# A change to a kernel

A Trainium2 kernel in raw Bass. Each change is traced through the code before it is run; then its result is given, and at the end why.

## The inputs

From the reference program:

~~~python
kernel_name = 'mk_decoder_postln_d2_seqx_r2_49fa31'
~~~

The reference program's inputs, by name, type and shape:

~~~text
x: float32 [2, 2048, 512]
ctx_1024: float32 [2, 77, 512]
L0_attn_A: float32 [512, 16, 16]
L0_attn_Bp: float32 [512, 16]
L0_attn_Cp: float32 [512, 16]
L0_attn_Dp: float32 [512]
L0_attn_Wg: float32 [512, 512]
L0_attn_bg: float32 [512]
L0_attn_gamma: float32 [512]
L0_attn_beta: float32 [512]
L0_xattn_Wk: float32 [512, 512]
L0_xattn_Wv: float32 [512, 512]
L0_xattn_bv: float32 [512]
L0_xattn_Wq: float32 [512, 512]
L0_xattn_bq: float32 [512]
L0_xattn_Wo: float32 [512, 512]
L0_xattn_bo: float32 [512]
L0_ffn_w_gate: float32 [1536, 512]
L0_ffn_w_up: float32 [1536, 512]
L0_ffn_w_down: float32 [512, 1536]
L1_attn_in_proj_w: float32 [2048, 512]
L1_attn_conv_w: float32 [1024, 1, 4]
L1_attn_conv_b: float32 [1024]
L1_attn_x_proj_w: float32 [33, 1024]
L1_attn_dt_proj_w: float32 [1024, 1]
L1_attn_dt_proj_b: float32 [1024]
L1_attn_A_log: float32 [16]
L1_attn_D: float32 [1024]
L1_attn_out_proj_w: float32 [512, 1024]
L1_attn_ln_g: float32 [1024]
L1_attn_ln_b: float32 [1024]
L1_xattn_Wq: float32 [512, 512]
L1_xattn_bq: float32 [512]
L1_xattn_Wk: float32 [512, 512]
L1_xattn_bk: float32 [512]
L1_xattn_Wv: float32 [512, 512]
L1_xattn_bv: float32 [512]
L1_xattn_Wo: float32 [512, 512]
L1_xattn_bo: float32 [512]
L1_ffn_rhs: float32 [512, 512]
~~~

## The kernel

This version passes the check below. Parts that the changes do not touch are left out, as marked.

~~~python
from contextlib import ExitStack
import numpy as np
import concourse.bass as bass
from concourse import mybir
ALU = mybir.AluOpType
ACT = mybir.ActivationFunctionType
AX = mybir.AxisListType
F32 = mybir.dt.float32
BF16 = mybir.dt.bfloat16
I16 = mybir.dt.int16
B, L, D = 2, 2048, 512
T = B * L
P = 128
KD = D // P
LC = 77
N0 = 16
CH = 8
G = D // CH
# ... lines 19 to 29 left out
        self.nc, self.ctx, self.stage, self.sems, self.free = nc, ctx, stage, [], {}
# ... lines 31 to 34 left out
        for i, sem in enumerate(self.sems):
# ... lines 36 to 41 left out
    def sb(self, name, shape, dt=F32):
        return self.ctx.enter_context(self.nc.sbuf_tensor(f"{self.stage}_{name}", shape, dt))
    def ps(self, name, shape, dt=F32):
        return self.ctx.enter_context(self.nc.psum_tensor(f"{self.stage}_{name}", shape, dt))
    def sem(self, name, free=0):
        self.sems.append(self.nc.alloc_semaphore(name=f"{self.stage}_{name}"))
        if free:
            self.free[self.sems[-1].name] = free
        return self.sems[-1]
# ... lines 51 to 55 left out
def front_stage(nc, x_t, wg_t, bg, xgp, ac_pk, b_pk, dp_pk, e0, mask, ident, keep, hp_d, ctx_t, cw, ffn_w, ffn_t):
    HB = G // GB
    NS = 4
    NI = HB // NS
    NT = 512
# ... lines 61 to 67 left out
    with ExitStack() as ctx:
        s = Scope(nc, ctx, "gp")
        msk, idn = s.sb("msk", [P, P]), s.sb("idn", [P, P])
# ... lines 71 to 97 left out
        cst, zset, out_d, h_tr, h_te, h_ok, pads, ones = [s.sem(n) for n in ("cst", "zset", "out_d", "h_tr", "h_te", "h_ok", "pads", "ones")]
        w_in, x_in = s.sem("w_in"), [s.sem("x_in0"), s.sem("x_in1")]
        mm, gated, prod, stored = s.sem("mm"), s.sem("gated"), s.sem("prod"), s.sem("stored")
# ... lines 101 to 106 left out
        fmx, fsk, fiv, f1, f2, f3, ftr, fev = [s.sem(n) for n in ("fmx", "fsk", "fiv", "f1", "f2", "f3", "ftr", "fev")]
# ... lines 108 to 219 left out
        def _(pe):
# ... lines 221 to 232 left out
            def turn_weights(j, o):
                n = j // 3
                pe.wait_ge(f3, 1 + n + 1)
                for k in range(4):
                    cols = slice((j % 3 * 4 + k) * P, (j % 3 * 4 + k + 1) * P)
# ... lines 238 to 301 left out
        def _(act):
# ... lines 303 to 320 left out
            def store_weights(j, o):
# ... lines 322 to 327 left out
                if n < 8:
                    rows = dst[:, :, (n % 4 * 3 + q) * P:(n % 4 * 3 + q + 1) * P]
                else:
                    rows = dst[:, 4 * q:4 * q + 4, n % 4 * P:(n % 4 + 1) * P]
# ... lines 332 to 376 left out
        def _(dve):
# ... lines 378 to 404 left out
            def turn(i, m, u):
                dve.wait_ge(p_bd[u], 1 + i * SQ + m + 1)
                if m == 0:
                    dve.wait_ge(sq[u], 1 + i * SQ)
                nc.vector.transpose(tbd[:, u].rearrange("p g n -> p (g n)"), pbd[:, u].rearrange("p g n -> p (g n)")).then_inc(t_bd[u], 1)
# ... lines 410 to 440 left out
def ssm_stage(nc, xgp, keep, hp_d, mask, ygp):
    HB = G // GB
    NP = HB // 2
# ... lines 444 to 446 left out
    with ExitStack() as ctx:
# ... lines 448 to 461 left out
        cst, toep = s.sem("cst"), s.sem("toep")
        loaded = [s.sem(f"loaded{v}") for v in range(NV)]
        stored, bex, b0x, bdx, tbx, obx, rgd, vmm, sev, kmm, kad, ymm, yev = [
# ... lines 465 to 494 left out
        def _(pool):
# ... lines 496 to 516 left out
            def outputs(i):
                for u in range(2):
                    pool.wait_ge(ymm[u], 1 + i)
                    expand(nc.gpsimd, ob[:, u], keep["ck"][:, groups(i, u)], msk[:]).then_inc(obx[u], 1)
# ... lines 521 to 534 left out
        def _(dve):
            def turn(i):
                for u in range(2):
                    dve.wait_ge(bex[u], 1 + i + 1)
                    dve.wait_ge(vmm[u], 1 + i)
                    nc.vector.transpose(rg[:, u].rearrange("p g n -> p (g n)"), be[:, u].rearrange("p g n -> p (g n)")).then_inc(rgd[u], 1)
# ... lines 541 to 572 left out
        def _(pe):
            for i in range(NP):
# ... lines 575 to 600 left out
                for u in range(2):
# ... lines 602 to 605 left out
                    for g in range(GB):
                        sv = S[:, u, g].rearrange("p (b j) -> p b j", b=B)
                        yp = psa[:, u, g].rearrange("p (b j) -> p b j", b=B)
# ... lines 609 to 620 left out
        self.stats, self.seen, self.aggr, self.root, self.rstd = [
            s.sem(f"{name}_{n}") for n in ("stats", "seen", "aggr", "root", "rstd")]
# ... lines 623 to 635 left out
def attn0_stage(nc, ygp, x_d, gamma, beta, bo, ident, keep, x2_d, amax_d):
# ... lines 637 to 639 left out
    A, X1, X2 = 0, 1, 2
    LAG = {A: 0, X1: 1, X2: 4}
    ITS = NB + LAG[X2]
    with ExitStack() as ctx:
        s = Scope(nc, ctx, "at0")
        idn = s.sb("idn", [P, P])
# ... lines 646 to 664 left out
        cst, set_, out, stored, amf = s.sem("cst"), s.sem("set"), s.sem("out"), s.sem("stored"), s.sem("amf")
        yin, xin = [s.sem("yin0"), s.sem("yin1")], [s.sem("xin0"), s.sem("xin1")]
        ytr, aok, agm, abt, sums, x1ok, xtr, xte = [s.sem(n) for n in ("ytr", "aok", "agm", "abt", "sums", "x1ok", "xtr", "xte")]
        sc, mxo, nmo, ex, rpo, prn, ptr, pte, vo, res, x2ok, amo = [s.sem(n) for n in (
# ... lines 669 to 876 left out
TB = 512
# ... lines 878 to 905 left out
def ffn_stage(nc, R, downT, ffn_t, ident, x2_d, amx_d, up_d, gate_d, g2_d, x3_d):
    NB = T // TB
    NG = NB * HB_
    NO, NZ, NC_ = 6, 3, 6
# ... lines 910 to 912 left out
    with ExitStack() as ctx:
        s = Scope(nc, ctx, "ff")
        idn = s.sb("idn", [P, P])
# ... lines 916 to 926 left out
        ps = s.ps("ps", [P, 8, TB])
# ... lines 928 to 935 left out
        idl, aml, xin, qa, qb, trd, tev, mm, ev, mxd, mset = [s.sem(n) for n in ("idl", "aml", "xin", "qa", "qb", "trd", "tev", "mm", "ev", "mxd", "mset")]
        a1, a2, sg, b1, b2, pr, gm, un = [s.sem(n) for n in ("a1", "a2", "sg", "b1", "b2", "pr", "gm", "un")]
        c2, c4, cmx = [s.sem(n) for n in ("c2", "c4", "cmx")]
        d1, d2, d3, dpr, r1, r2, dmm, res, rin, yok, yst = [s.sem(n) for n in ("d1", "d2", "d3", "dpr", "r1", "r2", "dmm", "res", "rin", "yok", "yst")]
# ... lines 940 to 951 left out
        def first(i):
# ... lines 953 to 981 left out
        def _(sp):
# ... lines 983 to 1067 left out
            def load_block(n):
                v, cols = n % 2, slice(n * TB, (n + 1) * TB)
# ... lines 1070 to 1357 left out
CB = DI // P
NS = 16
NX = 2 * NS + 1
def inner_stage(nc, x3_d, ident, win_t, conv_w, conv_b, xp_t, dtw, dtb, a_log, sel_b, keepA, flag, u_d, dt_d, w_d, xd_d, xt_d):
    NB = T // TB
    with ExitStack() as ctx:
        s = Scope(nc, ctx, "in")
        idn = s.sb("idn", [P, P])
# ... lines 1366 to 1383 left out
        q1, dg = s.sb("q1", [3, 1]), s.sb("dg", [3, 3])
# ... lines 1385 to 1387 left out
        ps = s.ps("ps", [P, 2, TB])
# ... lines 1389 to 1391 left out
        cst, idl, ones, xin, rmm, rev, xic, cvc, cv, halo = [s.sem(n) for n in ("cst", "idl", "ones", "xin", "rmm", "rev", "xic", "cvc", "cv", "halo")]
        uok, xdm, xde, pdm, ab, rl, ex, p1, w1, r0, pt1 = [s.sem(n) for n in ("uok", "xdm", "xde", "pdm", "ab", "rl", "ex", "p1", "w1", "r0", "pt1")]
# ... lines 1394 to 1405 left out
        def on_dve(m, c):
            return m == NB - 1 and c % 2 == 1
# ... lines 1408 to 1412 left out
        def _(sp):
# ... lines 1414 to 1418 left out
            for n in range(NB + 2):
                m, l = n - 1, n - 2
                cols, back, last = [slice(i * TB, (i + 1) * TB) for i in (n, m, l)]
# ... lines 1422 to 1448 left out
        def _(pe):
            pe.wait_ge(idl, 17)
            pe.wait_ge(ones, 2)
            def transposes(n):
                pe.wait_ge(xin, 1 + n * 16 + 16)
                for k in range(KD):
                    r = n * RG + k
                    pe.wait_ge(rev, 1 + max(r - 1, 0))
                    for a in range(4):
                        last = nc.tensor.transpose(ps[:, r % 2, a * P:(a + 1) * P], x[:, a, k * P:(k + 1) * P], idn[:])
# ... lines 1459 to 1476 left out
            for n in range(NB + 1):
                m = n - 1
                if n < NB:
                    transposes(n)
                    if n == 0:
                        pe.wait_ge(cst, 1 + 8 * 16)
# ... lines 1483 to 1495 left out
            nc.tensor.transpose(ps[0:3, 0, 0:P], q3[:], idn[:]).then_inc(bt, 1)
            pe.wait_ge(bd1, 3)
            nc.tensor.matmul(ps[:, 1, 0:3], one[:], dg[:], start=True, stop=True).then_inc(bm, 1)
            pe.wait_ge(vt, 2)
            nc.tensor.transpose(ps[0:1, 0, 0:P], vm[:], idn[:]).then_inc(bt, 1)
        @block.scalar
        def _(act):
            def copy_xt(n):
                act.wait_ge(xts, 1 + n * 16)
                for k in range(KD):
                    r = n * RG + k
                    act.wait_ge(rmm, 1 + r + 1)
                    nc.scalar.copy(xt[:, k], ps[:, r % 2]).then_inc(rev, 1)
            def copy_xi(n, c):
# ... lines 1510 to 1512 left out
                if n + 1 < NB and n + 1 != NB // B:
                    nc.scalar.copy(xi[:, (n + 1) % 2, c, 0:3], ps[:, r % 2, TB - 3:TB]).then_inc(halo, 1)
                elif n + 1 < NB:
                    act.sem_inc(halo)
                nc.scalar.copy(xi[:, n % 2, c, 3:], ps[:, r % 2]).then_inc(rev, 1)
            def copy_xd(m):
# ... lines 1519 to 1522 left out
                nc.scalar.copy(xd[:], px[0:NX]).then_inc(xde, 1)
            def exps(m, cs):
                act.wait_ge(pdm, 1 + m + 1)
                for c in cs:
                    act.wait_ge(pt1, 1 + max(m - 1, 0) * CB + (c + 1 if m else 0))
                    nc.scalar.activation(E[:, c], px[:], ACT.Abs, scale=wd[:, c:c + 1], bias=bd[:, c:c + 1]).then_inc(ab, 1)
                for c in cs:
                    act.wait_ge(wst[m % 2][c], 1 + m // 2 * 16)
                    nc.scalar.activation(V[:, m % 2, c], px[:], ACT.Relu, scale=wd[:, c:c + 1], bias=bd[:, c:c + 1]).then_inc(rl, 1)
                for c in cs:
                    act.wait_ge(ab, 1 + m * CB + c + 1)
                    nc.scalar.activation(E[:, c], E[:, c], ACT.Exp, scale=-1.0).then_inc(ex, 1)
# ... lines 1535 to 1579 left out
        def _(pool):
            nc.gpsimd.memset(one[:], 1.0).then_inc(ones, 1)
            nc.gpsimd.memset(q3[:], -3.0e38).then_inc(bq, 1)
            def one_plus(m, c):
                pool.wait_ge(ex, 1 + m * CB + c + 1)
                pool.wait_ge(dst[m % 2][c], 1 + m // 2 * 16)
                pool.wait_ge(wk, 1 + max(m - 2, 0) * CB + (c + 1 if m > 1 else 0))
                nc.gpsimd.tensor_scalar(Wm[:, m % 2, c], E[:, c], 1.0, 1.0, ALU.mult, ALU.add).then_inc(p1, 1)
            def less_one(m, c):
                pool.wait_ge(*after(m, c, p1, p1v))
                nc.gpsimd.tensor_scalar(Wm[:, m % 2, c], Wm[:, m % 2, c], 1.0, -1.0, ALU.mult, ALU.add).then_inc(w1, 1)
# ... lines 1591 to 1593 left out
            def relu_plus(m, c):
                pool.wait_ge(*after(m, c, r0, r0v))
                pool.wait_ge(rl, 1 + m * CB + c + 1)
                nc.gpsimd.tensor_tensor(V[:, m % 2, c], V[:, m % 2, c], E[:, c], ALU.add).then_inc(pt1, 1)
# ... lines 1598 to 1601 left out
            for n in range(1, NB + 2):
                m, l = n - 1, n - 2
                if l >= 0:
                    for c in range(CB):
                        if not on_dve(l, c):
                            times_u(l, c)
                if m < NB:
                    cs = [c for c in range(CB) if not on_dve(m, c)]
# ... lines 1610 to 1619 left out
        def _(dve):
            dve.wait_ge(cst, 1 + 8 * 16)
# ... lines 1622 to 1626 left out
            nc.vector.tensor_reduce(slow[:], keepA[:], AX.X, ALU.max).then_inc(nok, 1)
            nc.vector.tensor_reduce(fast[:], keepA[:], AX.X, ALU.min).then_inc(nok, 1)
            def conv(n, c):
# ... lines 1630 to 1634 left out
                nc.vector.tensor_scalar(a, xi[:, n % 2, c, 3:], cw[:, c, 3:4], cb[:, c:c + 1], ALU.mult, ALU.add).then_inc(cvc, 1)
                for k in range(3):
# ... lines 1637 to 1639 left out
                    o = nc.vector.scalar_tensor_tensor(out=a if k < 2 else acc[:, c], in0=xi[:, n % 2, c, k:k + TB], scalar=cw[:, c, k:k + 1], in1=a,
                                                       op0=ALU.mult, op1=ALU.add)
                    o.then_inc(cvc if k < 2 else cv, 1)
            def extremes(m):
                dve.wait_ge(xde, 1 + m + 1)
                nc.vector.tensor_reduce(xmx[:, m:m + 1], xd[:], AX.X, ALU.max).then_inc(xr_, 1)
                nc.vector.tensor_reduce(xmn[:, m:m + 1], xd[:], AX.X, ALU.min).then_inc(xr_, 1)
            def largest_u(m, h):
                cs = slice(h * (CB // 2), (h + 1) * (CB // 2))
                dve.wait_ge(uok, 1 + m * CB + CB)
                nc.vector.tensor_reduce(mxu[:, m, cs], u[:, m % 2, cs], AX.X, ALU.max, apply_absolute_value=True).then_inc(umd, 1)
            def dts(m, cs):
                for c in cs:
# ... lines 1653 to 1655 left out
                    nc.vector.tensor_tensor(lb[:, i % LB], lb[:, i % LB], V[:, m % 2, c], ALU.add).then_inc(ds, 1)
# ... lines 1657 to 1660 left out
            def gather_bounds():
# ... lines 1662 to 1664 left out
                nc.vector.tensor_reduce(q3[0:1, 0:1], xmx[0:1], AX.X, ALU.max).then_inc(bq, 1)
                nc.vector.tensor_scalar(xmn[:], xmn[:], -1.0, None, ALU.mult).then_inc(bv, 1)
                dve.wait_ge(bv, 2)
                nc.vector.tensor_reduce(q3[0:1, 1:2], xmn[0:1], AX.X, ALU.max).then_inc(bq, 1)
                nc.vector.tensor_tensor(xmx[:], xmx[:], xmn[:], ALU.max).then_inc(bv, 1)
                nc.vector.tensor_reduce(um[:], mxu[:].rearrange("p n c -> p c n"), AX.X, ALU.max).then_inc(bv, 1)
# ... lines 1671 to 1673 left out
                nc.vector.tensor_reduce(q3[0:NX, 2:3], xmx[:], AX.X, ALU.max).then_inc(bq, 1)
            def spread_bounds():
                dve.wait_ge(bt, 2)
                nc.vector.tensor_reduce(q1[:], ps[0:3, 0, 0:P], AX.X, ALU.max).then_inc(bd1, 1)
                dve.wait_ge(bd1, 2)
                nc.vector.tensor_scalar(dg[:], idn[0:3, 0:3], q1[:, 0:1], None, ALU.mult).then_inc(bd1, 1)
            def bounds_of_dt():
# ... lines 1681 to 1691 left out
                nc.vector.tensor_tensor(vb[:, 0], vb[:, 0], bd[:], ALU.add).then_inc(ak, 1)
                dve.wait_ge(ak, 7)
                nc.vector.tensor_scalar(vb[:, 0], vb[:, 0], 40.0, None, ALU.min).then_inc(bv, 1)
            def bounds():
# ... lines 1696 to 1701 left out
                nc.vector.scalar_tensor_tensor(out=hb_[:, 0], in0=eb[:], scalar=slow[:, 0:1], in1=um[:], op0=ALU.add, op1=ALU.mult).then_inc(ak, 1)
                nc.vector.tensor_tensor(hb_[:, 1], eb[:], um[:], ALU.mult).then_inc(ak, 1)
                dve.wait_ge(ak, 11)
                nc.vector.tensor_reduce(viol[:, 0:2], hb_[:], AX.X, ALU.max).then_inc(ak, 1)
# ... lines 1706 to 1710 left out
                nc.vector.tensor_reduce(vm[:], viol[:], AX.X, ALU.max).then_inc(vt, 1)
            def softplus(m, c):
                dve.wait_ge(ex, 1 + m * CB + c + 1)
                dve.wait_ge(dst[m % 2][c], 1 + m // 2 * 16)
                dve.wait_ge(wk, 1 + (m - 2) * CB + c + 1)
                nc.vector.tensor_scalar(Wm[:, m % 2, c], E[:, c], 1.0, 1.0, ALU.mult, ALU.add).then_inc(p1v, 1)
                dve.wait_ge(*after(m, c, p1, p1v))
                nc.vector.tensor_scalar(Wm[:, m % 2, c], Wm[:, m % 2, c], 1.0, -1.0, ALU.mult, ALU.add).then_inc(w1v, 1)
# ... lines 1719 to 1722 left out
                nc.vector.tensor_tensor(V[:, m % 2, c], V[:, m % 2, c], E[:, c], ALU.add).then_inc(pt1v, 1)
# ... lines 1724 to 1744 left out
                dts(NB - 2, (c, c + 1))
            largest_u(NB - 1, 0)
            largest_u(NB - 1, 1)
            extremes(NB - 1)
            gather_bounds()
            softplus(NB - 1, 1)
            spread_bounds()
            softplus(NB - 1, 3)
            bounds_of_dt()
            softplus(NB - 1, 5)
            softplus(NB - 1, 7)
            for c in range(CB):
                dts(NB - 1, (c,))
                if on_dve(NB - 1, c):
                    times_u(NB - 1, c)
                if c == 3:
                    bounds()
            dve.wait_ge(bt, 3)
            nc.vector.tensor_reduce(flag[:], ps[0:1, 0, 0:P], AX.X, ALU.max).then_inc(vt, 1)
            dve.wait_ge(vt, 3)
# ... lines 1765 to 1785 stand in the diff
        tmp = s.sb("tmp", [P, 1])
# ... lines 1787 to 1797 stand in the diff
        block = ctx.enter_context(nc.Block())
        def place(k):
# ... lines 1800 to 1810 stand in the diff
        UZ = 8
        NT = NU_ // UZ
        @block.sync
        def _(sp):
            sp.dma_start(idn[:], ident).then_inc(cst, 16)
            def load_dt_w(j):
                i, c = divmod(j, CB)
                cols = slice(i * TC, (i + 1) * TC)
                sp.dma_start(dt[:, j % 2], dt_d[c * P:(c + 1) * P, cols]).then_inc(din[j % 2], 16)
# ... lines 1820 to 1858 stand in the diff
            sp.dma_start(z_d[(CB - 1) * P:CB * P, (T // TB - 1) * TB:T], zo[:]).then_inc(zst, 16)
            sp.wait_ge(zst, 1 + NT * 16)
        @block.gpsimd
        def _(pool):
# ... lines 1863 to 1890 stand in the diff
                i, _, n = place(k)
# ... lines 1892 to 1905 stand in the diff
                act.dma_start(y_d[c * P:(c + 1) * P, i * TC:(i + 1) * TC], yo[:]).then_inc(yst, 16)
# ... lines 1907 to 1948 stand in the diff
            dve.wait_ge(f3, 2)
            nc.vector.sem_inc(seen)
            clips = dve.value_load(fi[0:1, 0:1], min_val=0, max_val=1)
# ... lines 1952 to 1972 stand in the diff
                        with dve.Fori(0, CB) as c:
                            for n in range(NS):
# ... lines 1975 to 1985 stand in the diff
                                    dve.wait_ge(hcs, 9 + b * CU + CU)
                                nc.vector.sem_inc(seen)
                                nc.vector.tensor_scalar(a, a, EXP_LOW, None, ALU.max)
                                nc.vector.tensor_scalar(x, x, 10.0, -10.0, ALU.min, ALU.max)
                                dve.drain()
                                if r == 0:
                                    nc.vector.tensor_scalar(h[:, 0:1], x[:, 0:1], 100.0, -100.0, ALU.min, ALU.max)
                                else:
                                    nc.vector.scalar_tensor_tensor(out=tmp[:], in0=a[:, 0:1], scalar=hc[:, bass.ds(c * NS + n, 1)], in1=x[:, 0:1], op0=ALU.mult, op1=ALU.add)
                                    dve.drain()
                                    nc.vector.tensor_scalar(h[:, 0:1], tmp[:], 100.0, -100.0, ALU.min, ALU.max)
                                with dve.Fori(1, TC) as t:
                                    dve.drain()
                                    nc.vector.scalar_tensor_tensor(out=tmp[:], in0=a[:, bass.ds(t, 1)], scalar=h[:, bass.ds(t - 1, 1)], in1=x[:, bass.ds(t, 1)], op0=ALU.mult, op1=ALU.add)
# ... lines 2000 to 2011 stand in the diff
        mean = s.sb("mean", [P, P])
        gc, bc, dc = s.sb("gc", [P, CB]), s.sb("bc", [P, CB]), s.sb("dc", [P, CB])
        wo = s.sb("wo", [P, CB, D])
        eps = s.sb("eps", [P, 1])
        y, z = s.sb("y", [P, 2, CB, TB]), s.sb("z", [P, 2, CB, TB])
        sq, u = s.sb("sq", [P, CB, TB]), s.sb("u", [P, CB, TB])
        rt = s.sb("rt", [P, 2, TB])
        x, o = s.sb("x", [P, NU, D]), s.sb("o", [P, NU, D])
        pm = s.ps("pm", [P, 2, TB])
        po = s.ps("po", [P, NU, D])
        nn = Norms(s, "nn")
        names = ("cst", "yin0", "yin1", "uin", "zin", "xin", "mm", "ctr", "sqd", "vm", "sd", "rs", "nr", "gb", "du", "gz", "om", "res", "ook",
                 "st", "seen", "zs")
        q = {n: s.sem(n) for n in names}
        s.start()
        block = ctx.enter_context(nc.Block())
        NB = T // TB
        yv, uv, zv = [d.rearrange("(c p) t -> p c t", p=P) for d in (y_d, u_d, z_d)]
        xr = x3_d.rearrange("(n a p) d -> n p a d", a=NU, p=P)
        xo = x4_d.rearrange("(n a p) d -> n p a d", a=NU, p=P)
        def blocks(eng, front, pair, back):
# ... lines 2033 to 2037 left out
            back(NB - 1, 1)
        @block.sync
        def _(sp):
            for t, v in ((gc, ln_g), (bc, ln_b), (dc, skip), (wo, wout_t.rearrange("(k p) e -> p k e", p=P))):
                sp.dma_start(t[:], v).then_inc(q["cst"], 16)
            def load_y(n, v, gated):
                sp.wait_ge(q["gz"], 1 + gated * CB)
                sp.sem_inc(q["seen"])
                sp.dma_start(y[:, v], yv[:, :, bass.ds(n * TB, TB)]).then_inc(q[f"yin{v}"], 16)
            def load_u(n):
                sp.wait_ge(q["du"], 1 + n * CB)
                sp.sem_inc(q["seen"])
                sp.dma_start(u[:], uv[:, :, bass.ds(n * TB, TB)]).then_inc(q["uin"], 16)
            def load_z(n, v, projected):
                sp.wait_ge(q["om"], 1 + projected * NU)
                sp.wait_ge(q["zin"], 1 + n * 16)
                sp.sem_inc(q["seen"])
                sp.dma_start(z[:, v], zv[:, :, bass.ds(n * TB, TB)]).then_inc(q["zin"], 16)
            def load_x(m):
                sp.wait_ge(q["ook"], 1 + m * NU)
                sp.sem_inc(q["seen"])
                sp.dma_start(x[:], xr[bass.ds(m, 1)].rearrange("n p a d -> (n p) a d")).then_inc(q["xin"], 16)
            def store(m):
                sp.wait_ge(q["ook"], 1 + m * NU + NU)
                sp.sem_inc(q["seen"])
                sp.dma_start(xo[bass.ds(m, 1)].rearrange("n p a d -> (n p) a d"), o[:]).then_inc(q["st"], 16)
# ... lines 2064 to 2069 left out
            def pair(n, m, v, more):
# ... lines 2071 to 2075 left out
                store(m)
            def back(m, v):
                load_x(m)
                store(m)
            blocks(sp, front, pair, back)
            sp.wait_ge(q["st"], 1 + NB * 16)
        @block.gpsimd
        def _(pool):
            nc.gpsimd.memset(mean[:], 1.0 / DI).then_inc(q["cst"], 16)
            nc.gpsimd.memset(eps[:], EPS).then_inc(q["cst"], 16)
            def gate(n, v):
                for c in range(CB):
                    pool.wait_ge(q["zs"], 1 + n + 1)
                    pool.wait_ge(q["du"], 1 + n * CB + c + 1)
                    nc.gpsimd.tensor_tensor(z[:, v, c], y[:, v, c], z[:, v, c], ALU.mult).then_inc(q["gz"], 1)
            blocks(pool, gate, lambda n, m, v, more: gate(n, v), lambda m, v: None)
        @block.tensor
        def _(pe):
            pe.wait_ge(q["cst"], 1 + 16 * 6)
            def means(n, v):
# ... lines 2096 to 2099 left out
                last.then_inc(q["mm"], 1)
# ... lines 2101 to 2125 left out
        def _(act):
            act.wait_ge(q["cst"], 1 + 16 * 6)
            def front(n, v):
                act.wait_ge(q["zin"], 1 + n * 16 + 16)
                nc.scalar.activation(z[:, v].rearrange("p c t -> p (c t)"), z[:, v].rearrange("p c t -> p (c t)"), ACT.Silu).then_inc(q["zs"], 1)
# ... lines 2131 to 2136 left out
                for c in range(CB):
                    act.wait_ge(q["nr"], 1 + n * CB + c + 1)
                    nc.scalar.activation(y[:, v, c], y[:, v, c], ACT.Identity, bias=bc[:, c:c + 1], scale=gc[:, c:c + 1]).then_inc(q["gb"], 1)
# ... lines 2140 to 2144 left out
        def _(dve):
            def centre(n, v):
                dve.wait_ge(q["mm"], 1 + n + 1)
                nc.vector.tensor_tensor(y[:, v], y[:, v], pm[:, 0].unsqueeze(1).broadcast_to([P, CB, TB]), ALU.subtract).then_inc(q["ctr"], 1)
            def scale_skip(n, v):
# ... lines 2150 to 2156 left out
                for c in range(CB):
                    dve.wait_ge(q["gb"], 1 + n * CB + c + 1)
                    nc.vector.scalar_tensor_tensor(out=y[:, v, c], in0=u[:, c], scalar=dc[:, c:c + 1], in1=y[:, v, c], op0=ALU.mult, op1=ALU.add).then_inc(q["du"], 1)
            def residual(m, tiles):
                dve.wait_ge(q["xin"], 1 + m * 16 + 16)
                for a in tiles:
                    dve.wait_ge(q["om"], 1 + m * NU + a + 1)
                    nc.vector.tensor_tensor(x[:, a], po[:, a], x[:, a], ALU.add).then_inc(q["res"], 1)
# ... lines 2165 to 2181 left out
            def back(m, v):
                residual(m, range(NU))
                norm(m)
            blocks(dve, front, pair, back)
NH, HD = 16, 32
HB4 = P // HD
def final_stage(nc, x4_d, ident, wq, bq, wo_, bo, rhs_t, keep, out_d):
# ... lines 2189 to 2191 left out
    NX_ = 3
    with ExitStack() as ctx:
        s = Scope(nc, ctx, "fi")
        idn = s.sb("idn", [P, P])
# ... lines 2196 to 2217 left out
        xin = [s.sem(f"xin{v}") for v in range(NX_)]
# ... lines 2219 to 2221 left out
        sc, mxo, sub, ex, smo, rpo, prn, ptr, pte, pv, ate = [s.sem(n) for n in (
            "sc", "mxo", "sub", "ex", "smo", "rpo", "prn", "ptr", "pte", "pv", "ate")]
# ... lines 2224 to 2230 left out
        CPB = NB // B
        def slots(n):
            return [k for k, j in ((0, n - 1), (1, n - 2)) if 0 <= j < NB]
        def normed(n):
            return NU * sum(len(slots(j)) for j in range(n + 1))
        @block.sync
        def _(sp):
            w = lambda a: a.rearrange("(k p) e -> p k e", p=P)
            def load_x(n):
                sp.dma_start(x[:, n % NX_], xr[n]).then_inc(xin[n % NX_], 16)
            sp.dma_start(idn[:], ident).then_inc(ldi, 16)
# ... lines 2242 to 2258 left out
        def _(pool):
# ... lines 2260 to 2262 left out
            for n in range(NB):
                for a in range(NU):
# ... lines 2265 to 2267 left out
                    nc.gpsimd.tensor_tensor(x[:, n % NX_, a], x[:, n % NX_, a], bor[:], ALU.add).then_inc(xbo, 1)
        @block.tensor
        def _(pe):
            pe.wait_ge(ldi, 17)
            def queries(n):
                pe.wait_ge(xin[n % NX_], 1 + (n // NX_ + 1) * 16)
                for k in range(KD):
                    if n:
                        pe.wait_ge(pte, 1 + (n - 1) * NU * KD + 2 * KD + k + 1)
                    for a in range(NU):
                        last = nc.tensor.transpose(big[:, k, a * P:(a + 1) * P], x[:, n % NX_, a, k * P:(k + 1) * P], idn[:])
# ... lines 2279 to 2285 left out
            def scores(n, a):
                pe.wait_ge(qe, 1 + n * KD + KD)
                for e in range(KD):
                    pe.wait_ge(sub, 1 + max((n * NU + a - 1) * KD + e + 1, 0))
                    last = nc.tensor.matmul(scp[:, e, 0:HK], qt[:, e, a * P:(a + 1) * P], kbd[:, n // CPB, e], start=True, stop=True)
# ... lines 2291 to 2301 left out
            def turn(n, a):
                pe.wait_ge(prn, 1 + n * NU + a + 1)
                for j in range(KD):
                    if a == 3 and n + 1 < NB:
                        pe.wait_ge(qe, 1 + (n + 1) * KD + j + 1)
                    elif a:
                        pe.wait_ge(pte, 1 + n * NU * KD + (a - 1) * KD + j + 1)
                    elif n:
                        pe.wait_ge(res, 1 + (n - 1) * NU + j + 1)
                    else:
                        pe.wait_ge(qe, 1 + j + 1)
                    for h in range(HB4):
                        last = nc.tensor.transpose(big[0:LC, j, h * P:(h + 1) * P], pr[:, a, j * HB4 + h], idn[:])
                    last.then_inc(ptr, 1)
            def values(n):
                pe.wait_ge(pte, 1 + (n + 1) * NU * KD)
                for h in range(NH):
                    g = (h % HB4) * HD
                    last = nc.tensor.matmul(big[g:g + HD, h // HB4], keep["v1"][:, n // CPB, h * HD:(h + 1) * HD], pt[:, h], start=True, stop=True)
# ... lines 2321 to 2368 left out
        def _(act):
# ... lines 2370 to 2381 left out
            def turned(n, a):
                act.wait_ge(pv, 1 + n * KD)
                for j in range(KD):
                    act.wait_ge(ptr, 1 + (n * NU + a) * KD + j + 1)
                    nc.scalar.copy(pt[:, j * HB4:(j + 1) * HB4, a * P:(a + 1) * P],
                                   big[0:LC, j].rearrange("p (h t) -> p h t", t=P)).then_inc(pte, 1)
# ... lines 2388 to 2424 left out
        def _(dve):
            dve.wait_ge(zero, 2)
            for g in range(HB4):
                rows = slice(g * HD, (g + 1) * HD)
# ... lines 2429 to 2548 left out
        sb = lambda n, sh: ctx.enter_context(nc.sbuf_tensor("keep_" + n, sh, F32))
        keep = {"k1": sb("k1", [P, KD, B * LC]), "v1": sb("v1", [LC, B, D])}
        keepA, flag = sb("A", [P, NS]), sb("flag", [1, 1])
# ... lines 2552 to 2573 left out
def kernel(**inp):
# ... lines 2575 to 2594 left out
    A = a[L0 + "A"]
# ... lines 2596 to 2612 left out
    out_d = nc.dram_tensor("out", (T, D), F32, kind="ExternalOutput").ap()
# ... lines 2614 to 2616 left out
~~~

## The check

Each version is built for the chip and then run in the instruction-level simulator with its race detector on. The run must end, and the outputs must be finite and agree with the reference within bounds. A version can fail by a data race, a semaphore race, a deadlock, NaN or inf, wrong values, a read of memory that it has not written, or a refusal by the build. The simulator fills memory that was never written with NaN and refuses most reads of bytes that still belong to an earlier tile.

## Change 1, to the kernel above

~~~diff
--- before.py
+++ after.py
@@ -1765,21 +1765,27 @@
 I32 = mybir.dt.int32
 EXP_LOW = 2.0611536224385579e-09
 TC = 1024
+ON_POOL = (3, 6, 10, 13)
+ON_PE = (1, 4, 8, 12)
 def scan_stage(nc, keepA, flag, ident, win_t, dt_d, w_d, xd_d, xt_d, y_d, z_d):
     NCH = T // TC
     CPB = NCH // B
     NU_ = NCH * CB * NS
     CU = CB * NS
-    PN = NS // 3
+    NP, NE = len(ON_POOL), len(ON_PE)
+    ND, NZ = NS - NP - NE, NS - NE
     RX, RZ = 4, 4
+    TQ = TC // P
     with ExitStack() as ctx:
         s = Scope(nc, ctx, "sc")
         idn = s.sb("idn", [P, P])
-        Bm, Cm = s.sb("Bm", [P, NS, TC]), s.sb("Cm", [P, NS, TC])
+        Bm, Cm = s.sb("Bm", [P, NS, TC]), s.sb("Cm", [P, NZ, TC])
         dt, w = s.sb("dt", [P, 2, TC]), s.sb("w", [P, 2, TC])
         X = s.sb("X", [P, RX, TC])
         Z = s.sb("Z", [P, RZ, TC])
-        H = s.sb("H", [P, TC])
+        H, G = s.sb("H", [P, TC]), s.sb("G", [P, 2, TC])
+        hT = s.sb("hT", [P, TQ, P])
+        cr, ct = s.sb("cr", [NS, TC]), s.sb("ct", [P, 2, TQ, NS])
         xz, wz, zo = s.sb("xz", [P, KD, TB]), s.sb("wz", [P, KD, P]), s.sb("zo", [P, TB])
         yo = s.sb("yo", [P, TC])
         hc = s.sb("hc", [P, CU])
@@ -1787,11 +1793,14 @@
         fi = s.sb("fi", [1, 1], I32)
         A = s.ps("A", [P, 2, TC])
         yp = s.ps("yp", [P, TC])
-        zp = s.ps("zp", [P, 2, TB])
-        cst, f3, ex, db, sn, cd, yev, yst, zm, zev, zst, seen = [
-            s.sem(n) for n in ("cst", "f3", "ex", "db", "sn", "cd", "yev", "yst", "zm", "zev", "zst", "seen")]
-        cp, mm, hcs = s.sem("cp", free=2), s.sem("mm", free=RZ), s.sem("hcs", free=8)
-        bc = [s.sem(f"bc{n}") for n in range(NS)]
+        zp = s.ps("zp", [P, TB])
+        tp = s.ps("tp", [P, TB])
+        cst, f3, ex, db, sn, cd, yev, yst, zm, zev, zst, seen, crd, ctm, ctk, tc = [
+            s.sem(n) for n in ("cst", "f3", "ex", "db", "sn", "cd", "yev", "yst", "zm", "zev", "zst", "seen", "crd", "ctm", "ctk", "tc")]
+        cp, hcs, te = s.sem("cp", free=2), s.sem("hcs", free=8), s.sem("te", free=4)
+        mm = s.sem("mm", free=NS)
+        bb = [s.sem(f"bb{n}") for n in range(NS)]
+        cc = [s.sem(f"cc{n}") for n in range(NS) if n not in ON_PE]
         din = [s.sem(f"din{n}") for n in range(2)]
         xin, wzi = [[s.sem(f"{n}{q}") for q in range(KD)] for n in ("xin", "wzi")]
         s.start()
@@ -1800,11 +1809,34 @@
             i, c, n = k // CU, k // NS % CB, k % NS
             return i, c, n
         def on_pool(n):
-            return n % 3 == 2 and n < NS - 1
+            return n in ON_POOL
+        def on_pe(n):
+            return n in ON_PE
+        def on_dve(n):
+            return not (on_pool(n) or on_pe(n))
         def pooled(k):
-            return k // NS * PN + k % NS // 3
-        def pooled_last(k):
-            return k - 3 if k % NS > 2 else k - 4
+            return k // NS * NP + sum(m < k % NS for m in ON_POOL)
+        def turned(k):
+            return k // NS * NE + sum(m < k % NS for m in ON_PE)
+        def on_own(k):
+            return k - pooled(k) - turned(k)
+        def zed(k):
+            return k - turned(k)
+        def last_of(k, group, back=1):
+            same = [m for m in group if m < k % NS]
+            if len(same) >= back:
+                return k // NS * NS + same[-back]
+            return (k // NS - 1) * NS + group[len(same) - back]
+        def added(k):
+            j, n = divmod(k, NS)
+            at = {m: (m + (3 if on_pe(m) else 2 if on_pool(m) else 0), on_dve(m), on_pool(m)) for m in range(NS)}
+            return j * NS + sum(at[m] <= at[n] for m in range(NS))
+        def same_z(k):
+            zs = [m for m in range(NS) if not on_pe(m)]
+            p = zs.index(k % NS) - RZ
+            return (k // NS + p // NZ) * NS + zs[p % NZ]
+        def ci(n):
+            return n - sum(m < n for m in ON_PE)
         def carried(k):
             i, _, _ = place(k)
             return i // CPB * CU + (k % CU + 1 if i % CPB == 0 else CU)
@@ -1820,39 +1852,48 @@
                 sp.dma_start(w[:, j % 2], w_d[c * P:(c + 1) * P, cols]).then_inc(din[j % 2], 16)
             def load_b_c(i, n):
                 cols = slice(i * TC, (i + 1) * TC)
-                sp.dma_start(Bm[:, n], xd_d[1 + n:2 + n, cols].partition_broadcast(P)).then_inc(bc[n], 16)
-                sp.dma_start(Cm[:, n], xd_d[1 + NS + n:2 + NS + n, cols].partition_broadcast(P)).then_inc(bc[n], 16)
+                sp.dma_start(Bm[:, n], xd_d[1 + n:2 + n, cols].partition_broadcast(P)).then_inc(bb[n], 16)
+                if not on_pe(n):
+                    sp.dma_start(Cm[:, ci(n)], xd_d[1 + NS + n:2 + NS + n, cols].partition_broadcast(P)).then_inc(cc[ci(n)], 16)
+            def load_rows(i):
+                sp.dma_start(cr[:], xd_d[1 + NS:1 + 2 * NS, i * TC:(i + 1) * TC]).then_inc(crd, 16)
             def load_xz(t, q):
                 sp.dma_start(xz[:, q], xt_d[q * P:(q + 1) * P, t // CB * TB:(t // CB + 1) * TB]).then_inc(xin[q], 16)
             def load_wz(t, q):
                 c = t % CB
                 sp.dma_start(wz[:, q], win_t[q * P:(q + 1) * P, DI + c * P:DI + (c + 1) * P]).then_inc(wzi[q], 16)
             load_dt_w(0)
+            load_rows(0)
             for n in range(NS):
                 load_b_c(0, n)
-                if n % 4 == 3:
-                    load_xz(0, n // 4)
-                    load_wz(0, n // 4)
+                if 1 <= n <= KD:
+                    load_xz(0, n - 1)
+                    load_wz(0, n - 1)
             load_dt_w(1)
             for k in range(NU_):
                 i, c, n = place(k)
-                j, t, q = k // NS, k // UZ, k // 2 % KD
+                j, t, q = k // NS, k // UZ, k % UZ - KD
                 if n == 0 and j and j + 1 < NCH * CB:
                     sp.wait_ge(ex, 1 + j * NS)
                     sp.wait_ge(db, 1 + j * NS)
                     load_dt_w(j + 1)
+                if n == 0 and c == CB - 2 and i + 1 < NCH:
+                    sp.wait_ge(ctm, 1 + (i + 1) * TQ)
+                    load_rows(i + 1)
                 if c == CB - 1 and i + 1 < NCH:
                     if on_pool(n):
                         sp.wait_ge(cp, 3 + pooled(k) + 1)
+                    elif on_pe(n):
+                        sp.wait_ge(db, 1 + k + 1)
                     else:
-                        sp.wait_ge(cd, 1 + k - pooled(k) + 1)
+                        sp.wait_ge(cd, 1 + on_own(k) + 1)
                     load_b_c(i + 1, n)
-                if k % 2 and t + 1 < NT:
+                if q >= 0 and t + 1 < NT:
                     sp.wait_ge(zm, 1 + t * KD + q + 1)
                     load_wz(t + 1, q)
                     if (t + 1) % CB == 0:
                         load_xz(t + 1, q)
-                if k % UZ == 4 and t:
+                if k % UZ == 3 and t:
                     sp.wait_ge(zev, 1 + t)
                     sp.dma_start(z_d[(t - 1) % CB * P:((t - 1) % CB + 1) * P, (t - 1) // CB * TB:((t - 1) // CB + 1) * TB], zo[:]).then_inc(zst, 16)
             sp.wait_ge(zev, 1 + NT)
@@ -1863,28 +1904,28 @@
             def products(k):
                 i, c, n = place(k)
                 j = k // NS
-                pool.wait_ge(bc[n], 1 + (i + 1) * 32)
+                pool.wait_ge(bb[n], 1 + (i + 1) * 16)
                 pool.wait_ge(din[j % 2], 1 + (j // 2 + 1) * 32)
                 if k >= RX:
                     pool.wait_ge(sn, 1 + k - RX + 1)
                 nc.gpsimd.tensor_tensor(X[:, k % RX], Bm[:, n], w[:, j % 2], ALU.mult).then_inc(db, 1)
             def outputs(k):
-                _, _, n = place(k)
+                i, _, n = place(k)
                 pool.wait_ge(sn, 1 + k + 1)
-                pool.wait_ge(mm, 1 + k + 1)
-                nc.gpsimd.tensor_tensor(Z[:, k % RZ], H[:], Cm[:, n], ALU.mult).then_inc(cp, 1)
+                pool.wait_ge(cc[ci(n)], 1 + (i + 1) * 16)
+                pool.wait_ge(mm, 1 + NS + (added(same_z(k)) if zed(k) >= RZ else 0))
+                nc.gpsimd.tensor_tensor(Z[:, zed(k) % RZ], H[:], Cm[:, ci(n)], ALU.mult).then_inc(cp, 1)
             for k in range(NU_):
                 products(k)
                 if k >= 2 and on_pool((k - 2) % NS):
                     outputs(k - 2)
-            outputs(NU_ - 2)
         @block.scalar
         def _(act):
             def decay(k):
                 _, _, n = place(k)
                 j = k // NS
                 act.wait_ge(din[j % 2], 1 + (j // 2 + 1) * 32)
-                if k > 1 and not on_pool((k - 2) % NS):
+                if k > 1 and on_dve((k - 2) % NS):
                     act.wait_ge(hcs, 9 + carried(k - 2))
                 nc.scalar.activation(A[:, k % 2], dt[:, j % 2], ACT.Exp, scale=keepA[:, n:n + 1]).then_inc(ex, 1)
             def carry(k):
@@ -1892,14 +1933,31 @@
                 if on_pool(n):
                     act.wait_ge(sn, 1 + k + 1)
                     last = H[:, TC - 1:TC]
+                elif on_pe(n):
+                    act.wait_ge(sn, 1 + k + 1)
+                    last = G[:, turned(k) % 2, TC - 1:TC]
                 else:
-                    act.wait_ge(cd, 1 + k - pooled(k) + 1)
+                    act.wait_ge(cd, 1 + on_own(k) + 1)
                     last = A[:, k % 2, TC - 1:TC]
                 if i % CPB == 0:
                     nc.scalar.copy(hc[:, k % CU:k % CU + 1], last).then_inc(hcs, 1)
+            def columns(i):
+                act.wait_ge(ctm, 1 + (i + 1) * TQ)
+                if i > 1:
+                    act.wait_ge(tc, 1 + (i - 1) * CB * NE * TQ)
+                nc.scalar.copy(ct[:, i % 2].rearrange("p b n -> p (b n)"), tp[:, 0:TQ * NS]).then_inc(ctk, 1)
+            def turn(k, h):
+                i, _, n = place(k)
+                act.wait_ge(te, 5 + turned(k) * 2 + h + 1)
+                if turned(k):
+                    act.wait_ge(mm, 1 + NS + added(last_of(k, ON_PE)))
+                act.wait_ge(ctk, 1 + i + 1)
+                for b in range(TQ // 2):
+                    q = h * (TQ // 2) + b
+                    nc.scalar.activation(hT[:, q], tp[:, b * P:(b + 1) * P], ACT.Copy, scale=ct[:, i % 2, q, n:n + 1]).then_inc(tc, 1)
             def store(j):
                 i, c = divmod(j, CB)
-                act.wait_ge(mm, 1 + RZ + (j + 1) * NS)
+                act.wait_ge(mm, 1 + NS + (j + 1) * NS)
                 act.wait_ge(yst, 1 + j * 16)
                 nc.scalar.copy(yo[:], yp[:]).then_inc(yev, 1)
                 act.wait_ge(yev, 1 + j + 1)
@@ -1907,42 +1965,81 @@
             def keep_z(t):
                 act.wait_ge(zm, 1 + (t + 1) * KD)
                 act.wait_ge(zst, 1 + t * 16)
-                nc.scalar.copy(zo[:], zp[:, t % 2]).then_inc(zev, 1)
+                nc.scalar.copy(zo[:], zp[:]).then_inc(zev, 1)
             decay(0)
             decay(1)
+            columns(0)
             for k in range(NU_):
+                i, c, n = place(k)
                 carry(k)
                 if k + 2 < NU_:
                     decay(k + 2)
-                if k >= NS and k % NS == 1:
-                    store(k // NS - 1)
-                if k >= UZ and k % UZ == 3:
+                if n == NS - 1:
+                    store(k // NS)
+                if k >= UZ and k % UZ == 1:
                     keep_z(k // UZ - 1)
-            store(NU_ // NS - 1)
+                if on_pe(n - 1):
+                    turn(k - 1, 0)
+                if on_pe(n - 2):
+                    turn(k - 2, 1)
+                if n == 0 and c == CB - 1 and i + 1 < NCH:
+                    columns(i + 1)
             keep_z(NT - 1)
             act.wait_ge(yst, 1 + NU_ // NS * 16)
         @block.tensor
         def _(pe):
             pe.wait_ge(cst, 17)
-            for k in range(NU_):
+            def rows(i, k):
+                pe.wait_ge(crd, 1 + (i + 1) * 16)
+                pe.wait_ge(tc, 1 + turned(k) * TQ)
+                for b in range(TQ):
+                    nc.tensor.transpose(tp[:, b * NS:(b + 1) * NS], cr[:, b * P:(b + 1) * P], idn[0:NS, 0:NS]).then_inc(ctm, 1)
+            def turn(k, h):
+                pe.wait_ge(sn, 1 + k + 1)
+                pe.wait_ge(tc, 1 + turned(k) * TQ + h * (TQ // 2))
+                pe.wait_ge(ctk, 1 + min(NCH, 1 + (k + NS) // CU))
+                for b in range(TQ // 2):
+                    last = nc.tensor.transpose(tp[:, b * P:(b + 1) * P], G[:, turned(k) % 2, h * TB + b * P:h * TB + (b + 1) * P], idn[:])
+                last.then_inc(te, 1)
+            def fold(k):
+                pe.wait_ge(tc, 1 + turned(k) * TQ + TQ)
+                for b in range(TQ):
+                    last = nc.tensor.matmul(yp[:, b * P:(b + 1) * P], hT[:, b], idn[:], start=False, stop=False)
+                last.then_inc(mm, 1)
+            def add(k):
                 _, _, n = place(k)
-                j = k // NS
                 if on_pool(n):
                     pe.wait_ge(cp, 3 + pooled(k) + 1)
                 else:
-                    pe.wait_ge(cd, 1 + k - pooled(k) + 1)
+                    pe.wait_ge(cd, 1 + on_own(k) + 1)
                 if n == 0:
-                    pe.wait_ge(yev, 1 + j)
+                    pe.wait_ge(yev, 1 + k // NS)
                 for e in range(TC // TB):
-                    last = nc.tensor.matmul(yp[:, e * TB:(e + 1) * TB], idn[:], Z[:, k % RZ, e * TB:(e + 1) * TB], start=(n == 0), stop=(n == NS - 1))
+                    last = nc.tensor.matmul(yp[:, e * TB:(e + 1) * TB], idn[:], Z[:, zed(k) % RZ, e * TB:(e + 1) * TB], start=(n == 0), stop=(n == NS - 1))
                 last.then_inc(mm, 1)
-                if k % 2:
-                    t, q = k // UZ, k // 2 % KD
-                    pe.wait_ge(xin[q], 1 + (t // CB + 1) * 16)
-                    pe.wait_ge(wzi[q], 1 + (t + 1) * 16)
-                    if q == 0:
-                        pe.wait_ge(zev, 1 + max(t - 1, 0))
-                    nc.tensor.matmul(zp[:, t % 2], wz[:, q], xz[:, q], start=(q == 0), stop=(q == KD - 1)).then_inc(zm, 1)
+            def gate(t, q):
+                pe.wait_ge(xin[q], 1 + (t // CB + 1) * 16)
+                pe.wait_ge(wzi[q], 1 + (t + 1) * 16)
+                if q == 0:
+                    pe.wait_ge(zev, 1 + t)
+                nc.tensor.matmul(zp[:], wz[:, q], xz[:, q], start=(q == 0), stop=(q == KD - 1)).then_inc(zm, 1)
+            rows(0, 0)
+            for k in range(NU_):
+                i, c, n = place(k)
+                if n == 0 and c == CB - 1 and i + 1 < NCH:
+                    rows(i + 1, k)
+                if on_pe(n - 1):
+                    turn(k - 1, 0)
+                if on_pe(n - 2):
+                    turn(k - 2, 1)
+                if on_pe(n - 3):
+                    fold(k - 3)
+                if on_pool(n - 2):
+                    add(k - 2)
+                if k % UZ >= KD:
+                    gate(k // UZ, k % UZ - KD)
+                if on_dve(n):
+                    add(k)
         @block.vector
         def _(dve):
             nc.vector.tensor_copy(fi[:], flag[:]).then_inc(f3, 1)
@@ -1952,21 +2049,26 @@
             with dve.If(clips == 0):
                 for k in range(NU_):
                     i, _, n = place(k)
-                    a, h = A[:, k % 2], H[:]
+                    a, h = A[:, k % 2], A[:, k % 2]
                     first = i % CPB == 0
                     dve.wait_ge(ex, 1 + k + 1)
                     dve.wait_ge(db, 1 + k + 1)
                     if on_pool(n):
+                        h = H[:]
                         dve.wait_ge(cp, 3 + pooled(k))
-                        dve.wait_ge(hcs, 9 + (carried(pooled_last(k)) if k >= 4 else 0))
+                        dve.wait_ge(hcs, 9 + (carried(last_of(k, ON_POOL)) if pooled(k) else 0))
+                    elif on_pe(n):
+                        h = G[:, turned(k) % 2]
+                        dve.wait_ge(te, 3 + 2 * turned(k))
+                        dve.wait_ge(hcs, 9 + (carried(last_of(k, ON_PE, 2)) if turned(k) > 1 else 0))
                     if not first:
                         dve.wait_ge(hcs, 9 + i // CPB * CU + k % CU + 1)
-                    nc.vector.tensor_tensor_scan(h if on_pool(n) else a, a, X[:, k % RX], 0.0 if first else hc[:, k % CU:k % CU + 1], ALU.mult, ALU.add).then_inc(sn, 1)
-                    if not on_pool(n):
+                    nc.vector.tensor_tensor_scan(h, a, X[:, k % RX], 0.0 if first else hc[:, k % CU:k % CU + 1], ALU.mult, ALU.add).then_inc(sn, 1)
+                    if on_dve(n):
                         dve.wait_ge(sn, 1 + k + 1)
-                        dve.wait_ge(mm, 1 + k + 1)
-                        dve.wait_ge(bc[n], 1 + (i + 1) * 32)
-                        nc.vector.tensor_tensor(Z[:, k % RZ], a, Cm[:, n], ALU.mult).then_inc(cd, 1)
+                        dve.wait_ge(mm, 1 + NS + (added(same_z(k)) if zed(k) >= RZ else 0))
+                        dve.wait_ge(cc[ci(n)], 1 + (i + 1) * 16)
+                        nc.vector.tensor_tensor(Z[:, zed(k) % RZ], a, Cm[:, ci(n)], ALU.mult).then_inc(cd, 1)
             with dve.If(clips == 1):
                 with dve.Fori(0, B) as b:
                     for r in range(CPB):
@@ -1975,11 +2077,13 @@
                                 j = (b * CPB + r) * CB + c
                                 k = j * NS + n
                                 a, x = A[:, n % 2], X[:, n % RX]
-                                h = H[:] if on_pool(n) else a
+                                h = H[:] if on_pool(n) else G[:, turned(n) % 2] if on_pe(n) else a
                                 dve.wait_ge(ex, 1 + k + 1)
                                 dve.wait_ge(db, 1 + k + 1)
                                 if on_pool(n):
-                                    dve.wait_ge(cp, 3 + j * PN + n // 3)
+                                    dve.wait_ge(cp, 3 + j * NP + pooled(n))
+                                if on_pe(n):
+                                    dve.wait_ge(te, 3 + j * 2 * NE + 2 * turned(n))
                                 if r == 0:
                                     dve.wait_ge(hcs, 2 + b * CU + c * NS + n)
                                 else:
@@ -2000,12 +2104,12 @@
                                     dve.drain()
                                     nc.vector.tensor_scalar(h[:, bass.ds(t, 1)], tmp[:], 100.0, -100.0, ALU.min, ALU.max)
                                 dve.drain().then_inc(sn, 1)
-                                if not on_pool(n):
+                                if on_dve(n):
                                     dve.wait_ge(sn, 1 + k + 1)
-                                    dve.wait_ge(mm, 1 + k + 1)
-                                    dve.wait_ge(bc[n], 1 + (b * CPB + r) * 32 + 32)
+                                    dve.wait_ge(mm, 1 + NS + j * NS + added(same_z(n)))
+                                    dve.wait_ge(cc[ci(n)], 1 + (b * CPB + r) * 16 + 16)
                                     nc.vector.sem_inc(seen)
-                                    nc.vector.tensor_tensor(Z[:, n % RZ], a, Cm[:, n], ALU.mult).then_inc(cd, 1)
+                                    nc.vector.tensor_tensor(Z[:, zed(n) % RZ], a, Cm[:, ci(n)], ALU.mult).then_inc(cd, 1)
 def outer_stage(nc, ln_g, ln_b, skip, wout_t, y_d, u_d, z_d, x3_d, x4_d):
     with ExitStack() as ctx:
         s = Scope(nc, ctx, "ou")
~~~

### Trace

1. The hunks in order.
 - Constants: `ON_POOL=(3,6,10,13)`, `ON_PE=(1,4,8,12)`. `Cm` shrinks to 12 rows; `G`, `hT`, `cr`, `ct` are new.
 - PSUM and semaphores: `zp` becomes one bank and `tp` is new; new `crd, ctm, ctk, tc, te`; `bc` splits into `bb`/`cc`; `mm` gets `free=NS`.
 - Index helpers: `pooled, turned, on_own, zed, last_of, added, same_z, ci`.
 - SP: `load_rows`, split B/C loads, moved z loads and z stores.
 - Pool: waits on `bb`, `cc`, `mm`.
 - ACT: `carry` from `G`, `columns`, `turn`, moved `store` and `keep_z`.
 - PE: `rows`, `turn`, `fold`, `add`, `gate`.
 - DVE: both branches write `G` for PE states.

2. Space. PSUM: `A` takes 4 banks, `yp` 2, `zp` 1, `tp` 1, which is 8 of 8. SBUF bytes per partition: Bm 65536, Cm 49152, dt and w 16384, X and Z 32768, H 4096, G 8192, hT 4096, cr 4096, ct 1024, xz 8192, wz 2048, zo 2048, yo 4096, hc 512, idn 512, tmp and fi 8, keep 2464+4096, keepA and flag 68. The sum is 209388, against about 208 KiB = 212992 usable by the Trainium skill's SBUF page. It fits by 3604; growth is 1 KiB over the passing version.

3. Constants. `CB`=8 fits the eight channels seen in `inner_stage`, so CU=128, NU_=512, NT=64. A semaphore starts at 1+free, as the old `mm ≥ 1+k+1` with free=4 shows: that is k-3 adds. So `mm` starts at 17, `cp` at 3, `te` at 5, `hcs` at 9.

4. Does `added` match PE order? PE at step n runs turns, then `fold(n-3)`, then pool `add(n-2)`, then the gate, then DVE `add(n)`. Keys are m+3 for PE, m+2 for Pool, m for DVE, with ties sorting fold, pool, dve. Step 15 gives fold(12), add(13), add(15), so all 16 stay inside one j and n=0 is first. The count agrees.

5. Z slots. The non-PE list is 0,2,3,5,6,7,9,10,11,13,14,15. `same_z(7)`: index 5-4=1, giving 2. `same_z(2)`: -3, giving 13 of the previous j. `zed` differs by 4 each time. The wait `1 + NS + added(same_z(k))` therefore covers the last PE reader. For k=0,2,3,5 the guard yields the base. The tensor page says matmuls complete in program order, so the last increment of an add is enough. Closed.

6. `G` slots. For k=8, turned=2, slot 0 was used by k=1. `te ≥ 3+2*2`=7 means two transposing halves done, both of k=1. `hcs ≥ 9+carried(last_of(8,ON_PE,2))`, where same=[1,4] and back 2 gives 1, so 11 covers carry(1). For n=4 of a later j, same=[1] gives group[-1]=12 of the previous j. Both readers, PE and ACT, are covered.

7. `H`. For k=6: `cp ≥ 3+1` covers outputs(3), and `hcs ≥ 9+carried(3)` covers its carry. Closed for the first branch. The `clips == 1` branch lacks this hcs value: at n=6 it waits only `hcs ≥ 8`, below the base. There carry(3) precedes decay(6) on ScalarE, and DVE waits `ex` for decay(6). The queue is strict FIFO by the skill, but decay(5) and decay(6) no longer wait on hcs, since 3 is pooled and 4 is on PE. The order thus rests on ACT completing in order. This matters only if that branch runs, and it needs a flag of 1. It remains a small doubt.

8. `A`. decay(k+2) overwrites the slot of k. For a DVE state it follows `cd` in carry(k) and `hcs`. For a PE or Pool state carry(k) waits `sn ≥ 1+k+1`, and nothing else reads that slot. ACT and DVE stay in different banks.

9. `tp` is one bank shared by PE writes and ACT reads.
 - `rows(i,k)` waits `tc ≥ 1+turned(k)*8`, so every earlier turn read is finished.
 - `turn(k,h)` waits for the previous half: `turned(k)*8 + h*4`.
 - After rows(1) at k=112, the next turn is k=113: `min(4, 1+129//128)`=2, so `ctk ≥ 3`, two columns copies done. For k=109, 125//128=0, one copy. At k≥496 the minimum holds it to 4, all there are.
 No unordered pair is left in that bank.

10. `ct` and `cr`. columns(2) writes slot 0 after `tc ≥ 1+256`, all 32 turns of chunk 0. ACT's turn reads it after `ctk ≥ 1+i+1`. `cr` is reloaded after `ctm ≥ 1+(i+1)*8`, when its eight transposes are done, and PE waits `crd`. Shapes: cr block [16,128] with `idn[0:16,0:16]` goes to tp [128,16]; 8*16=128 columns match the copy.

11. Arithmetic of the PE path. tp[t,p]=G[p,t]. ACT scales by ct[t], that is C at that time, a [128,1] scale operand, which the skill allows for ACTIVATE. The matmul `hT[:, b]`, `idn` returns [p,t] into `yp`. Half h writes q=4h..4h+3, matching columns h*512+b*128. The flags are false, and add(0) with start set the bits over both whole banks, so fold accumulates. State 15 carries stop. `hT` reuse: ACT waits `mm` past the previous fold. Correct.

12. `yp` and `zp`. store(j) waits for all 16 increments; add(0) of the next j waits `yev ≥ 1+j`, and no fold of the next j precedes it. gate(t,0) waits `zev ≥ 1+t`, after keep_z(t-1), so one bank suffices.

13. B and C reload. In the last c of a chunk, SP waits `cp` for Pool, `db` for PE, `cd` for DVE. Pool outputs follow their product; cd implies db. PE states have no `Cm` row. `cc` has 12 entries and `ci(15)`=11. Each load is waited for before its successor is issued, so counts of 16 are unambiguous.

14. Does a cycle arise?
 - ACT at step 5 turn(4,0) needs fold(1), PE step 4, which needs ACT turn(1,1) at step 3.
 - PE turn(k,1) at k+2 needs ACT at k+1; fold at k+3 needs ACT at k+2.
 - ACT store at n=15 needs PE step 15: add(13) needs Pool step 15, whose product needs only sn(11); add(15) needs DVE 15, whose decay was ACT step 13, and mm of state 10, PE step 12.
 - ACT columns(1) at k=112 needs PE rows at 112, after PE step 111, with `cr` loaded by SP at k=96.
 - gate(t,0) at 8t+4 needs keep_z(t-1) at ACT 8t+1, which needs the gate at 8t-1 and the SP store at 8(t-1)+3.
 - SP at k=125 waits cp(13), needing Pool step 127, still the same chunk's B.
 Each edge points to an earlier or already reached step. No cycle is found.

15. Tail. The dropped `outputs(NU_ - 2)` is right, as n=14 is not pooled; the last is outputs(509) at k=511. SP stores z of t=63 after `zev ≥ 1+64`. store(31) comes at k=511.

16. The second branch's counts: `te ≥ 3+j*8+2*turned(n)` and `mm ≥ 17+j*16+added(same_z(n))` stay consistent at j=0, since the negative value of same_z(0)=-5 only lowers the wait.

17. Forecast. The riskiest new access is PE's writing of `tp` against ACT's `columns` and `turn` reads; `pe.wait_ge(ctk, ...)` with the `tc` waits closes it. What remains is the H order of step 7 in the clipping branch. A pass is expected.

Verdict before the run: it passes the check (chance of passing: 82 in 100).

### Result

The version passed the check. It also gave the right result on a Trainium2 chip.

## Why change 1 passed

A near version was refused by the build:

~~~text
AssertionError: ran out of SBUF while allocating tensor sc_xz (dt.float32[128, 4, 512]); need 8192B, have 4448B (base=224896, top=229344)
  line 2731, in kernel: build(nc, ap["x_d"], ap["x_t"], ap["ctx_t"], ap, ap["ident"], ap["mask"], ap["e0"], ap["sel"], out_d)
  line 2688, in build: scan_stage(nc, keepA, flag, ident, w["win_t"], d["dt"], d["w"], d["xd"], d["xt"], d["y"], d["z"])
  line 1789, in scan_stage: xz, wz, zo = s.sb("xz", [P, KD, TB]), s.sb("wz", [P, KD, P]), s.sb("zo", [P, TB])
  line 43, in sb: return self.ctx.enter_context(self.nc.sbuf_tensor(f"{self.stage}_{name}", shape, dt))
~~~

From that version to this one (the hunks that bear on the fault; 6 others are left out):

~~~diff
--- before.py
+++ after.py
@@ -1780,11 +1780,11 @@
         s = Scope(nc, ctx, "sc")
         idn = s.sb("idn", [P, P])
-        Bm, Cm = s.sb("Bm", [P, NS, TC]), s.sb("Cm", [P, NS, TC])
+        Bm, Cm = s.sb("Bm", [P, NS, TC]), s.sb("Cm", [P, NZ, TC])
         dt, w = s.sb("dt", [P, 2, TC]), s.sb("w", [P, 2, TC])
         X = s.sb("X", [P, RX, TC])
         Z = s.sb("Z", [P, RZ, TC])
         H, G = s.sb("H", [P, TC]), s.sb("G", [P, 2, TC])
-        hT = s.sb("hT", [P, 2, TB])
-        cr, ct = s.sb("cr", [NS, TC]), s.sb("ct", [P, TQ, NS])
+        hT = s.sb("hT", [P, TQ, P])
+        cr, ct = s.sb("cr", [NS, TC]), s.sb("ct", [P, 2, TQ, NS])
         xz, wz, zo = s.sb("xz", [P, KD, TB]), s.sb("wz", [P, KD, P]), s.sb("zo", [P, TB])
         yo = s.sb("yo", [P, TC])
@@ -1837,6 +1836,6 @@
             p = zs.index(k % NS) - RZ
             return (k // NS + p // NZ) * NS + zs[p % NZ]
-        def c_of(n):
-            return cc[n - sum(m < n for m in ON_PE)]
+        def ci(n):
+            return n - sum(m < n for m in ON_PE)
         def carried(k):
             i, _, _ = place(k)
@@ -1856,5 +1855,5 @@
                 sp.dma_start(Bm[:, n], xd_d[1 + n:2 + n, cols].partition_broadcast(P)).then_inc(bb[n], 16)
                 if not on_pe(n):
-                    sp.dma_start(Cm[:, n], xd_d[1 + NS + n:2 + NS + n, cols].partition_broadcast(P)).then_inc(c_of(n), 16)
+                    sp.dma_start(Cm[:, ci(n)], xd_d[1 + NS + n:2 + NS + n, cols].partition_broadcast(P)).then_inc(cc[ci(n)], 16)
             def load_rows(i):
                 sp.dma_start(cr[:], xd_d[1 + NS:1 + 2 * NS, i * TC:(i + 1) * TC]).then_inc(crd, 16)
@@ -1945,18 +1944,16 @@
             def columns(i):
                 act.wait_ge(ctm, 1 + (i + 1) * TQ)
-                for e in range(NE):
-                    act.wait_ge(dg[e], 1 + i * TQ)
-                nc.scalar.copy(ct[:].rearrange("p b n -> p (b n)"), tp[:, 0:TQ * NS]).then_inc(ctk, 1)
-            def diagonal(i, n, b):
-                act.wait_ge(cst, 17)
-                act.wait_ge(ctk, 1 + i + 1)
-                if i:
-                    act.wait_ge(mm, 1 + NS + added((i * CB - 1) * NS + n))
-                nc.scalar.activation(Cm[:, n, b * P:(b + 1) * P], idn[:], ACT.Copy, scale=ct[:, b, n:n + 1]).then_inc(dg[turned(n)], 1)
+                if i > 1:
+                    act.wait_ge(tc, 1 + (i - 1) * CB * NE * TQ)
+                nc.scalar.copy(ct[:, i % 2].rearrange("p b n -> p (b n)"), tp[:, 0:TQ * NS]).then_inc(ctk, 1)
             def turn(k, h):
+                i, _, n = place(k)
                 act.wait_ge(te, 5 + turned(k) * 2 + h + 1)
                 if turned(k):
                     act.wait_ge(mm, 1 + NS + added(last_of(k, ON_PE)))
-                nc.scalar.copy(hT[:, h], tp[:]).then_inc(tc, 1)
+                act.wait_ge(ctk, 1 + i + 1)
+                for b in range(TQ // 2):
+                    q = h * (TQ // 2) + b
+                    nc.scalar.activation(hT[:, q], tp[:, b * P:(b + 1) * P], ACT.Copy, scale=ct[:, i % 2, q, n:n + 1]).then_inc(tc, 1)
             def store(j):
                 i, c = divmod(j, CB)
@@ -2013,10 +2003,7 @@
                 last.then_inc(te, 1)
             def fold(k):
-                i, _, n = place(k)
-                pe.wait_ge(tc, 1 + 2 * turned(k) + 2)
-                pe.wait_ge(dg[turned(n)], 1 + (i + 1) * TQ)
+                pe.wait_ge(tc, 1 + turned(k) * TQ + TQ)
                 for b in range(TQ):
-                    h, f = divmod(b, TQ // 2)
-                    last = nc.tensor.matmul(yp[:, b * P:(b + 1) * P], hT[:, h, f * P:(f + 1) * P], Cm[:, n, b * P:(b + 1) * P], start=False, stop=False)
+                    last = nc.tensor.matmul(yp[:, b * P:(b + 1) * P], hT[:, b], idn[:], start=False, stop=False)
                 last.then_inc(mm, 1)
             def add(k):
~~~

The tightest place is SBUF. The near version kept `Cm` at `[P, NS, TC]`, 65536 bytes per partition, because `diagonal` wrote PE states' rows there for `fold` to read. From `idn` through `ct` it needed 201728 bytes. The message's base of 224896 therefore leaves 23168 for what was allocated earlier. `xz` needed 8192 and only 4448 remained, 3744 short.

The passing line is `Bm, Cm = s.sb("Bm", [P, NS, TC]), s.sb("Cm", [P, NZ, TC])`. It drops four rows (16384 bytes), while `ct` grows by 512. The base before `xz` becomes 209024, and everything through `fi` adds 16904, giving 225928 against the message's top of 229344. That is about 3416 spare, before any padding of the two tiny tensors.

The smaller buffer is sound because PE states no longer use `Cm`. C is applied by `scale=ct[:, i % 2, q, n:n + 1]`, `fold` multiplies by `idn[:]`, and `ci` packs the other twelve states into rows 0 to 11, each loaded under the same index.

The rule, from the message, is that the whole allocation must end below its top. The TensorE side is held by the `tc` and `ctk` waits on the single `tp` bank.

The trace in hindsight. The forecast was right. Step 2 decided it, with steps 9 to 11 closing the new PE path.

Step 2's "It fits by 3604" is false: the message's base and top leave at most 3416.

Step 9's "For k=109" is false: 109 % 16 is 13, a Pool state. The last PE state before `rows(1, 112)` is 108, and 124 // 128 is also 0.

Step 14's "whose product needs only sn(11)" is false: `products` also waits on `bb[n]` and `din[j % 2]`. Its closing "Each edge points to an earlier or already reached step" is also false as worded: SP at k=125 waits for Pool step 127, a later one. No cycle follows, because that Pool step needs no load that SP issues from k=125 on.

Step 3 inferred the start values with `Scope.start` left out. The doubt of step 7 concerns the `clips == 1` branch; the result does not show that this branch ran, so it stays open.

To carry over. When a change adds on-chip buffers to a nearly full SBUF, add up every tensor in bytes, and where a buffer is shrunk to make room, check that every access uses the packed index and that the dropped rows have no reader left.
